# A change to a kernel

A Trainium2 kernel in raw Bass. Each change is traced through the code before it is run; then its result is given, and at the end why.

## The inputs

From the reference program:

~~~python
kernel_name = 'mk_adj_ffn_d1_adj_r2_f0e5ef'
~~~

The reference program's inputs, by name, type and shape:

~~~text
x: float32 [2048, 128]
adj: int32 [2048, 2048]
L0_gnn_positions: float32 [2048, 3]
L0_gnn_curv_feats: float32 [2048, 6]
L0_gnn_W: float32 [128, 128]
L0_gnn_a_l: float32 [8, 16]
L0_gnn_a_r: float32 [8, 16]
L0_gnn_Wc: float32 [8, 6]
L0_gnn_gate: float32 []
L0_ffn_ln1_w: float32 [128]
L0_ffn_ln2_w: float32 [128]
L0_ffn_wq: float32 [128, 128]
L0_ffn_wk: float32 [64, 128]
L0_ffn_wv: float32 [64, 128]
L0_ffn_wo: float32 [128, 128]
L0_ffn_router_w: float32 [8, 128]
L0_ffn_w1: float32 [8, 341, 128]
L0_ffn_w2: float32 [8, 128, 341]
L0_ffn_w3: float32 [8, 341, 128]
~~~

## The kernel

This version passes the check below. Parts that the changes do not touch are left out, as marked.

~~~python
from contextlib import ExitStack
import numpy as np
import concourse.bass as bass
from concourse import mybir
F32 = mybir.dt.float32
F32R = mybir.dt.float32r
BF16 = mybir.dt.bfloat16
I32 = mybir.dt.int32
ALU = mybir.AluOpType
ACT = mybir.ActivationFunctionType
AX = mybir.AxisListType
P = 128
N = 2048
C = 128
NT = N // P
H, D, CF = 8, 16, 6
GI = P // H
GROUPS = N // GI
GPT = P // GI
FR = GI * CF
ER_ROW, CJ_ROW, PAD_ROW, MASK_ROW = FR, FR + H, FR + H + CF, P - GI
HALF = N // 2
LSLOTS = 4
HW = 32
AVG = 4
AVN = AVG * GI
TBANK = [0, 1, 2, 1]
MASKED = 1e9
SLOPE = 0.2
LN_EPS = 1e-5
RMS_EPS = 1e-6
NH, NKV, HD = 4, 2, 32
NREP = NH // NKV
ROPE_BASE = 10000.0
VW = 64
TC = 512
CUT = 1e30
NE, HID = 8, 341
HK = [(0, 128), (128, 128), (256, HID - 256)]
def constants():
    p = np.arange(P)
    c = {}
    c["ident"] = np.eye(P, dtype=np.float32)
    coef = np.zeros((P, P), np.float32)
    i_of, h_of = p // H, p % H
    for r in range(FR):
        coef[r] = 2.0 * (i_of == r // CF)
    for r in range(H):
        coef[ER_ROW + r] = SLOPE / (1 - SLOPE) * (h_of == r)
    coef[CJ_ROW:PAD_ROW] = -1.0
    for r in range(GI):
        coef[MASK_ROW + r] = MASKED * (i_of == r)
    c["coef"] = coef
    gated = np.zeros((P, 2), np.float32)
    gated[:FR, 0] = 1
    gated[CJ_ROW:PAD_ROW, 0] = 1
    gated[:, 1] = 1 - gated[:, 0]
    c["gated"] = gated
    c["headsel"] = (p[:, None] // D == h_of[None, :]).astype(np.float32)
    c["nodesel"] = ((1 - SLOPE) * (i_of[:, None] == np.arange(GI)[None, :])).astype(np.float32)
    inv = 1.0 / ROPE_BASE ** (np.arange(0, HD, 2, dtype=np.float32) / HD)
    freqs = np.outer(np.arange(N, dtype=np.float32), inv)
    emb = np.concatenate([freqs, freqs], axis=-1)
    sign = np.where(np.arange(HD) < HD // 2, -1.0, 1.0).astype(np.float32)
    c["cosT"] = np.tile(np.cos(emb).T, (NH, 1))
    c["sinT"] = np.tile((np.sin(emb) * sign).T, (NH, 1))
    c["causal_ts"] = np.where(p[None, :] > p[:, None], -CUT, 0.0).astype(np.float32)
    c["causal_st"] = c["causal_ts"].T
    c["descend"] = np.tile(np.arange(NE, 0, -1, dtype=np.float32), (P, 1))
    return c
class Names:
    def __init__(self, nc, ctx):
        self.nc, self.ctx = nc, ctx
    def sb(self, name, shape, dt=F32):
        return self.ctx.enter_context(self.nc.sbuf_tensor(name, shape, dt))
    def ps(self, name, shape, dt=F32):
        return self.ctx.enter_context(self.nc.psum_tensor(name, shape, dt))
    def sem(self, name):
        return self.ctx.enter_context(self.nc.semaphore(name))
def chain(engine, semaphore, start=0):
    count = [start]
    def link(instruction):
        instruction.then_inc(semaphore, 1)
        count[0] += 1
        engine.wait_ge(semaphore, count[0])
    return link
def bc(ap, n):
    return ap.rearrange("p (a o) -> p a o", o=1).to_broadcast([ap.shape[0], ap.shape[1], n])
def graph_setup(nc, d, x_sb, values, er08, cj, ci, el08, feat, wlog, ident):
    with ExitStack() as ctx:
        m = Names(nc, ctx)
# ... lines 92 to 117 left out
        def _(sp):
            sp.dma_start(x_sb[:, :, :], d["x"].rearrange("(t p) c -> p t c", p=P)).then_inc(loaded_x, 16)
            for dst, name in ((ident, "ident"), (wt, "WT"), (arl, "a_rl"), (hsel, "headsel"), (nsel, "nodesel"),
                              (val, "curvw"), (coef, "coef"), (gated, "gated"), (ci, "curv_i")):
                sp.dma_start(dst[:, :], d[name]).then_inc(loaded, 16)
            sp.dma_start(gate[:, :], d["gate"].to_broadcast([P, 1])).then_inc(loaded, 16)
            for i in range(GI):
                sp.dma_start(cj[CF * i:CF * i + CF, :], d["curvT"]).then_inc(loaded, 16)
            sp.wait_ge(zeroed, 1)
            for b in range(2):
                sp.dma_start(feat[CJ_ROW:PAD_ROW, b, :], d["curvT"]).then_inc(spread, 16)
            sp.wait_ge(er_done, 4)
            for b in range(2):
                sp.dma_start(feat[ER_ROW:CJ_ROW, b, :], er08[0:H, :]).then_inc(spread, 16)
            sp.wait_ge(spread, 64)
        @block.gpsimd
        def _(pool):
            pool.memset(feat[96:P, :, :], 0.0).then_inc(zeroed, 1)
        @block.vector
        def _(dve):
            link = chain(dve, link_s)
            dve.memset(eps[:, :], LN_EPS).then_inc(fixed, 1)
            link(dve.memset(values[:, :, :, :], 0.0))
            link(dve.memset(values[:, :, :, D:D + 1], 1.0))
            dve.wait_ge(loaded_x, 16)
            link(dve.tensor_reduce(stat[:, 0, :], x_sb[:, :, :], AX.X, ALU.add))
            link(dve.tensor_scalar(stat[:, 1, :], stat[:, 0, :], 1.0 / C, None, ALU.mult))
            dve.tensor_tensor(xc[:, :, :], x_sb[:, :, :], bc(stat[:, 1, :], C), ALU.subtract).then_inc(centred, 1)
            dve.wait_ge(loaded, 16 * (10 + GI))
            for n in range(2):
                dve.tensor_scalar(ar[:, n, :], hsel[:, :], arl[:, n:n + 1], None, ALU.mult).then_inc(ar_ready, 1)
            link(dve.tensor_scalar(gated[:, 0:1], gated[:, 0:1], gate[:, 0:1], None, ALU.mult))
            link(dve.tensor_tensor(gate[:, :], gated[:, 0:1], gated[:, 1:2], ALU.add))
            link(dve.scalar_tensor_tensor(wlog[:, :], val[:, :], gate[:, 0:1], coef[:, :], ALU.mult, ALU.mult))
            dve.wait_ge(squared, 1)
            dve.tensor_reduce(stat[:, 2, :], sq[:, :, :], AX.X, ALU.add).then_inc(var_ready, 1)
            dve.wait_ge(std_ready, 1)
            link(dve.reciprocal(stat[:, 4, :], stat[:, 3, :]))
            dve.tensor_tensor(sq[:, :, :], xc[:, :, :], bc(stat[:, 4, :], C), ALU.mult).then_inc(xn_ready, 1)
            for q in range(4):
                dve.wait_ge(xt_ps, q + 1)
                dve.tensor_copy(xt[:, 512 * q:512 * q + 512], ps[:, q, :]).then_inc(xt_ready, 1)
            for q in range(4):
                dve.wait_ge(h_ps, q + 1)
                dve.tensor_copy(ht[:, 512 * q:512 * q + 512], ps[:, 4 + q, :]).then_inc(h_ready, 1)
            for q in range(4):
                dve.wait_ge(v_ps, q + 1)
                dve.tensor_copy(values[:, 4 * q:4 * q + 4, :, 0:D],
                                ps[:, q, :].rearrange("p (t h e) -> p t h e", t=4, h=H)).then_inc(v_done, 1)
            dve.wait_ge(e_ps, 8)
            dve.tensor_tensor(sq[:, :, :].rearrange("p t (g i) -> p (t g) i", i=GI),
                              ps[:, 0:4, :].rearrange("p q (g i) -> p (q g) i", i=GI),
                              nsel[:, :].rearrange("p (o i) -> p o i", o=1).to_broadcast([P, GROUPS, GI]),
                              ALU.mult).then_inc(el_mul, 1)
            dve.wait_ge(el_mul, 1)
            dve.tensor_reduce(el08[:, :], sq[:, :, :].rearrange("p t (g i) -> p (t g) i", i=GI), AX.X,
                              ALU.add).then_inc(el_done, 1)
        @block.scalar
        def _(act):
            act.wait_ge(centred, 1)
            act.activation(sq[:, :, :], xc[:, :, :], ACT.Square).then_inc(squared, 1)
            act.wait_ge(var_ready, 1)
            act.wait_ge(fixed, 1)
            act.activation(stat[:, 3, :], stat[:, 2, :], ACT.Sqrt, bias=eps[:, 0:1], scale=1.0 / C).then_inc(std_ready, 1)
            for q in range(4):
                act.wait_ge(e_ps, q + 1)
                act.mul(er08[:, 512 * q:512 * q + 512], ps[:, 4 + q, :], 1 - SLOPE).then_inc(er_done, 1)
        @block.tensor
        def _(pe):
            pe.wait_ge(loaded, 16 * (10 + GI))
            pe.wait_ge(xn_ready, 1)
            for q in range(4):
                for k in range(4):
                    mm = pe.transpose(ps[:, q, P * k:P * k + P], sq[:, 4 * q + k, :], ident[:, :])
                mm.then_inc(xt_ps, 1)
            for q in range(4):
                pe.wait_ge(xt_ready, q + 1)
                pe.matmul(ps[:, 4 + q, :], wt[:, :], xt[:, 512 * q:512 * q + 512], start=True, stop=True).then_inc(h_ps, 1)
            for q in range(4):
                for k in range(4):
                    t = 4 * q + k
                    mm = pe.matmul(ps[:, q, P * k:P * k + P], xt[:, P * t:P * t + P], wt[:, :], start=True, stop=True)
                mm.then_inc(v_ps, 1)
            pe.wait_ge(ar_ready, 2)
            pe.wait_ge(h_ready, 4)
            for q in range(4):
                pe.matmul(ps[:, 4 + q, :], ar[:, 0, :], ht[:, 512 * q:512 * q + 512], start=True, stop=True).then_inc(e_ps, 1)
            pe.wait_ge(v_done, 4)
            for q in range(4):
                pe.matmul(ps[:, q, :], ar[:, 1, :], ht[:, 512 * q:512 * q + 512], start=True, stop=True).then_inc(e_ps, 1)
def graph_attention(nc, d, x_sb, values, er08, cj, ci, el08, feat, wlog, ident):
    AHEAD = 2
    with ExitStack() as ctx:
# ... lines 211 to 216 left out
        mx = m.sb("ga_mx", [P, 4, LSLOTS])
# ... lines 218 to 220 left out
        tps = m.ps("ga_tps", [P, 3, 512])
# ... lines 222 to 245 left out
        def tiles(engine, body):
            body(0, True, False)
            with engine.Fori(1, NT - 1) as t:
                body(t, True, True)
            body(NT - 1, False, True)
        def moved(g, q):
            dst = probs_t[:, g // AVG % 2, 4 * q:4 * q + 4, :, GI * (g % AVG):GI * (g % AVG) + GI]
            src = tps[:, TBANK[q], :].rearrange("p (k i h) -> p k h i", k=4, h=H)
            return dst, src
        @block.sync
        def _(sp):
            adj_rows = d["adj"].rearrange("(t p) j -> t p j", p=P)
            def mask_rows(t, g):
                if not (isinstance(t, int) and t == 0 and g < 2):
                    sp.wait_ge(logit_half, 2 * (t * GPT + g - 1))
                sp.dma_start(feat[MASK_ROW:P, g % 2, :], mask[GI * g:GI * g + GI, :]).then_inc(mask_in[g % 2], 16)
            def tile_of_rows(t):
                sp.wait_ge(mask_ready, t + 1)
                if not (isinstance(t, int) and t == NT - 1):
                    nxt = t + 1 if isinstance(t, int) else sp.snap(t + 1)
                    sp.dma_start(adj[:, :], adj_rows[bass.ds(nxt, 1)].rearrange("o p j -> (o p) j")).then_inc(adj_in, 16)
                for g in range(GPT):
                    mask_rows(t, g)
            sp.dma_start(adj[:, :], adj_rows[0]).then_inc(adj_in, 16)
            tile_of_rows(0)
            with sp.Fori(1, NT - 1) as t:
                tile_of_rows(t)
            tile_of_rows(NT - 1)
        @block.vector
        def _(dve):
            def make_mask(t):
                dve.wait_ge(adj_in, 16 * (t + 1))
                if not (isinstance(t, int) and t == 0):
                    for b in range(2):
                        dve.wait_ge(mask_in[b], 16 * (GPT // 2) * t)
                dve.tensor_scalar(mask[:, :], adj[:, :], 0.0, 1.0, ALU.is_gt, ALU.subtract).then_inc(mask_ready, 1)
            def features(t, g):
                first = isinstance(t, int) and t == 0
                if not (first and g < 2):
                    dve.wait_ge(logit_half, 2 * (t * GPT + g - 1))
                col = t * GPT + g
                dve.tensor_scalar(feat[0:FR, g % 2, :], cj[:, :], ci[0:FR, bass.ds(col, 1)], 0.0,
                                  ALU.subtract, ALU.max).then_inc(feat_ready, 1)
            def add_half(t, g, half):
                s = g % LSLOTS
# ... lines 291 to 297 left out
                dve.tensor_tensor_reduce(part, lps[:, 2 * half:2 * half + 2, :].rearrange("p q n -> p (q n)"), part, 1.0,
                                         -3e38 if half == 0 else mx[:, 0, s:s + 1], ALU.add, ALU.max,
                                         mx[:, half, s:s + 1]).then_inc(max_half, 1)
            def shift(t, g):
                s = g % LSLOTS
                dve.wait_ge(max_half, 2 * (t * GPT + g) + 2)
                dve.tensor_scalar(mx[:, 2, s:s + 1], mx[:, 1, s:s + 1], -0.5 * MASKED, None, ALU.is_gt).then_inc(keep_ready, 1)
                dve.wait_ge(keep_ready, t * GPT + g + 1)
                dve.scalar_tensor_tensor(mx[:, 3, s:s + 1], mx[:, 1, s:s + 1], -1.0, mx[:, 2, s:s + 1],
                                         ALU.mult, ALU.mult).then_inc(shift_ready, 1)
            def move(t, g, q):
                dve.wait_ge(turned, 4 * (t * GPT + g) + q + 1)
                if not (isinstance(t, int) and t == 0 and g < 2 * AVG) and g % AVG == 0:
                    dve.wait_ge(av_ready, 2 * t + g // AVG - 1)
                dve.tensor_copy(*moved(g, q)).then_inc(dve_moved, 1)
# ... lines 313 to 324 left out
            for g in range(AHEAD):
# ... lines 326 to 328 left out
                if g == 0:
                    features(0, 2)
            def body(t, ahead, earlier):
                for g in range(GPT):
                    if g == AVG + 1 and earlier:
# ... lines 334 to 350 left out
        def _(act):
            def relu_part(t, g):
                if not (isinstance(t, int) and t == 0 and g < LSLOTS):
                    act.wait_ge(turned, 4 * (t * GPT + g - LSLOTS + 1))
                act.activation(logits[:, g % LSLOTS, :], er08[:, :], ACT.Relu,
                               bias=el08[:, bass.ds(t * GPT + g, 1)]).then_inc(relu_ready, 1)
            def exponent(t, g):
                s = g % LSLOTS
                act.wait_ge(shift_ready, t * GPT + g + 1)
                act.activation(logits[:, s, :], logits[:, s, :], ACT.Exp, bias=mx[:, 3, s:s + 1],
                               scale=mx[:, 2, s:s + 1]).then_inc(probs_ready, 1)
            def move(t, g, q):
                act.wait_ge(turned, 4 * (t * GPT + g) + q + 1)
                if not (isinstance(t, int) and t == 0) and g % AVG == 0:
                    act.wait_ge(av_ready, 2 * t + g // AVG - 1)
                act.copy(*moved(g, q)).then_inc(act_moved, 1)
            def move_av(t, b):
                act.wait_ge(av_ready, 2 * t + b + 1)
                if b == 0 and not (isinstance(t, int) and t == 0):
                    act.wait_ge(out_turned, t)
                act.copy(av_sb[:, :, AVN * b:AVN * b + AVN], av_view).then_inc(av_moved, 1)
            for g in range(AHEAD + 1):
                relu_part(0, g)
            exponent(0, 0)
            def body(t, ahead, earlier):
                for g in range(GPT):
                    if g == AVG and earlier:
                        move_av(t - 1, 1)
                    u, v = divmod(g + 1, GPT)
                    if u == 0 or ahead:
                        exponent(t + u, v)
                    move(t, g, 0)
                    u, v = divmod(g + AHEAD + 1, GPT)
                    if u == 0 or ahead:
                        relu_part(t + u, v)
                    move(t, g, 2)
                    if g == GPT - 1:
                        move_av(t, 0)
            tiles(act, body)
            move_av(NT - 1, 1)
        @block.tensor
        def _(pe):
# ... lines 393 to 434 left out
            def turn_out(t):
                pe.wait_ge(act_moved, 2 * (GPT * t + GPT + AVG + 1) if not (isinstance(t, int) and t == NT - 1) else 2 * GROUPS)
                pe.wait_ge(av_moved, 2 * t + 2)
                for q in range(2):
                    mm = pe.transpose(tps[:, 2, P * q:P * q + P], av_sb[:, q, :], ident[:, :])
                mm.then_inc(out_turned, 1)
            for g in range(AHEAD):
                product(0, g, 0)
                product(0, g, 1)
            def body(t, ahead, earlier):
                for g in range(GPT):
                    u, v = divmod(g + AHEAD, GPT)
# ... lines 447 to 464 left out
            turn_out(NT - 1)
def block_input(nc, d, x_sb, y, ident, qs, ks, vx):
    with ExitStack() as ctx:
        m = Names(nc, ctx)
# ... lines 469 to 472 left out
        ln1 = m.sb("bi_ln1", [P, 1])
        wq = m.sb("bi_wq", [P, 2, NH * HD])
        wk = m.sb("bi_wk", [P, 2, NKV * HD])
        wv = m.sb("bi_wv", [P, NKV * HD])
        cos = m.sb("bi_cos", [P, N])
        sin = m.sb("bi_sin", [P, N])
        rot = m.sb("bi_rot", [P, 2, 2, TC])
        q_hi = m.sb("bi_q_hi", [P, N], F32R)
        q_lo = m.sb("bi_q_lo", [P, N], F32R)
        k_hi = m.sb("bi_k_hi", [NKV * HD, N], F32R)
        k_lo = m.sb("bi_k_lo", [NKV * HD, N], F32R)
        qf = m.sb("bi_qf", [P, N])
        kf = m.sb("bi_kf", [NKV * HD, N])
        ps = m.ps("bi_ps", [P, 8, 512])
        loaded, tables = m.sem("bi_loaded"), m.sem("bi_tables")
# ... lines 488 to 496 left out
        def _(sp):
            sp.dma_start(ln1[:, :], d["ln1"]).then_inc(loaded, 16)
            for k in range(2):
                sp.dma_start(wq[:, k, :], d["wqT"][k]).then_inc(loaded, 16)
                sp.dma_start(wk[:, k, :], d["wkT"][k]).then_inc(loaded, 16)
            sp.dma_start(wv[:, :], d["wvT"]).then_inc(loaded, 16)
            sp.dma_start(cos[:, :], d["cosT"]).then_inc(tables, 16)
            sp.dma_start(sin[:, :], d["sinT"]).then_inc(tables, 16)
            sp.wait_ge(split, 2)
            for g in range(NKV):
                rows = slice(HD * g, HD * g + HD)
                for part, src in enumerate((k_hi, k_hi, k_lo)):
                    sp.dma_start(ks[HD * part:HD * part + HD, g, :].bitcast(F32), src[rows, :].bitcast(F32)).then_inc(stacked, 16)
            sp.wait_ge(split, 4)
            for h in range(NH):
                rows = slice(HD * h, HD * h + HD)
                for part, src in enumerate((q_hi, q_lo, q_hi)):
                    sp.dma_start(qs[HD * part:HD * part + HD, h, :].bitcast(F32), src[rows, :].bitcast(F32)).then_inc(stacked, 16)
            sp.wait_ge(stacked, 16 * 3 * (NKV + NH))
        @block.gpsimd
        def _(pool):
            pool.memset(ks[3 * HD:3 * HD + 1, :, :].bitcast(F32), 1.0).then_inc(fixed, 1)
            pool.wait_ge(fixed, 1)
            pool.memset(vx[:, :, :, :], 0.0).then_inc(fixed, 1)
            pool.wait_ge(fixed, 2)
            pool.memset(vx[:, :, :, HD:HD + 1], 1.0).then_inc(fixed, 1)
        @block.vector
        def _(dve):
            link = chain(dve, link_s)
            link(dve.memset(eps[:, 0:1], LN_EPS))
            link(dve.memset(eps[:, 1:2], RMS_EPS))
            link(dve.tensor_reduce(stat[:, 0, :], x_sb[:, :, :], AX.X, ALU.add))
            link(dve.tensor_scalar(stat[:, 1, :], stat[:, 0, :], 1.0 / C, None, ALU.mult))
            dve.tensor_tensor(y[:, :, :], x_sb[:, :, :], bc(stat[:, 1, :], C), ALU.subtract).then_inc(centred, 1)
            dve.wait_ge(squared, 1)
            dve.tensor_reduce(stat[:, 2, :], sq[:, :, :], AX.X, ALU.add).then_inc(sum_ready, 1)
            dve.wait_ge(std_ready, 1)
            link(dve.reciprocal(stat[:, 4, :], stat[:, 3, :]))
            dve.tensor_tensor(y[:, :, :], y[:, :, :], bc(stat[:, 4, :], C), ALU.mult).then_inc(y_ready, 1)
            dve.wait_ge(squared, 2)
            dve.tensor_reduce(stat[:, 5, :], sq[:, :, :], AX.X, ALU.add).then_inc(sum_ready, 1)
            dve.wait_ge(std_ready, 2)
            link(dve.reciprocal(stat[:, 7, :], stat[:, 6, :]))
            dve.tensor_tensor(sq[:, :, :], y[:, :, :], bc(stat[:, 7, :], C), ALU.mult).then_inc(h_ready, 1)
            dve.wait_ge(loaded, 96)
            for q in range(4):
                dve.wait_ge(ht_ps, q + 1)
                dve.tensor_scalar(ht[:, 512 * q:512 * q + 512], ps[:, q, :], ln1[:, 0:1], None, ALU.mult).then_inc(ht_ready, 1)
            dve.wait_ge(tables, 32)
            for q in range(4):
                cols = slice(512 * q, 512 * q + 512)
                for n, (rows, dst) in enumerate(((NKV * HD, kf), (NH * HD, qf))):
                    bank = 4 * ((q + 1) % 2) + 2 * n
                    u = 2 * q + n
                    dve.wait_ge(qk_ps, u + 1)
                    dve.tensor_tensor(rot[0:rows, n, 0, :], ps[0:rows, bank, :], cos[0:rows, cols], ALU.mult).then_inc(rotated, 1)
                    dve.tensor_tensor(rot[0:rows, n, 1, :], ps[0:rows, bank + 1, :], sin[0:rows, cols], ALU.mult).then_inc(qk_used, 1)
                    dve.wait_ge(rotated, u + 1)
                    dve.wait_ge(qk_used, u + 1)
                    dve.tensor_tensor(dst[:, cols], rot[0:rows, n, 0, :], rot[0:rows, n, 1, :], ALU.add).then_inc(q_done, 1)
                    dve.wait_ge(q_done, u + 1)
            for src, hi, lo in ((kf, k_hi, k_lo), (qf, q_hi, q_lo)):
                last = dve.tensor_copy(hi[:, :], src[:, :]).then_inc(split, 1)
                dve.wait_ge(split, 1 if src is kf else 3)
                dve.tensor_tensor(lo[:, :], src[:, :], hi[:, :].bitcast(F32), ALU.subtract).then_inc(split, 1)
        @block.scalar
        def _(act):
            act.wait_ge(centred, 1)
            act.activation(sq[:, :, :], y[:, :, :], ACT.Square).then_inc(squared, 1)
            act.wait_ge(sum_ready, 1)
            act.activation(stat[:, 3, :], stat[:, 2, :], ACT.Sqrt, bias=eps[:, 0:1], scale=1.0 / C).then_inc(std_ready, 1)
            act.wait_ge(y_ready, 1)
            act.activation(sq[:, :, :], y[:, :, :], ACT.Square).then_inc(squared, 1)
            act.wait_ge(sum_ready, 2)
            act.activation(stat[:, 6, :], stat[:, 5, :], ACT.Sqrt, bias=eps[:, 1:2], scale=1.0 / C).then_inc(std_ready, 1)
            act.wait_ge(fixed, 3)
            for q in range(2):
                act.wait_ge(v_ps, q + 1)
                act.copy(vx[:, 8 * q:8 * q + 8, :, 0:HD],
                         ps[:, 2 * q, :].rearrange("p (t g e) -> p t g e", t=8, g=NKV)).then_inc(v_done, 1)
        @block.tensor
        def _(pe):
            pe.wait_ge(h_ready, 1)
            for q in range(4):
                for k in range(4):
                    mm = pe.transpose(ps[:, q, P * k:P * k + P], sq[:, 4 * q + k, :], ident[:, :])
                mm.then_inc(ht_ps, 1)
            pe.wait_ge(loaded, 96)
            for q in range(4):
                pe.wait_ge(ht_ready, q + 1 if q == 0 else 4)
                for n, w in enumerate((wk, wq)):
                    bank = 4 * ((q + 1) % 2) + 2 * n
                    if q >= 2:
                        pe.wait_ge(qk_used, 2 * (q - 2) + n + 1)
                        pe.wait_ge(rotated, 2 * (q - 2) + n + 1)
                    for r in range(2):
                        mm = pe.matmul(ps[0:w.shape[2], bank + r, :], w[:, r, :], ht[:, 512 * q:512 * q + 512],
                                       start=True, stop=True)
                    mm.then_inc(qk_ps, 1)
            pe.wait_ge(qk_used, 8)
            pe.wait_ge(rotated, 8)
            for q in range(2):
                for k in range(8):
                    t = 8 * q + k
                    mm = pe.matmul(ps[:, 2 * q, 64 * k:64 * k + 64], ht[:, P * t:P * t + P], wv[:, :], start=True, stop=True)
                mm.then_inc(v_ps, 1)
def causal_attention(nc, d, qs, ks, vx, ident, u_sb):
    with ExitStack() as ctx:
        m = Names(nc, ctx)
        probs = m.sb("ca_probs", [P, 3, 2, TC])
        mx = m.sb("ca_mx", [P, NH, NT, 4])
        neg = m.sb("ca_neg", [P, NH, NT])
        negt = m.sb("ca_negt", [2 * NT, NKV, P], F32R)
        identb = m.sb("ca_identb", [P, P], BF16)
        cut = m.sb("ca_cut", [P, 2, P])
        cutb = m.sb("ca_cutb", [P, 2, TC], BF16)
        sps = m.ps("ca_sps", [P, 2, 512])
        tps = m.ps("ca_tps", [P, 2, 2, TC])
        ops = m.ps("ca_ops", [P, 2, TC])
        loaded, fixed, link_s = m.sem("ca_loaded"), m.sem("ca_fixed"), m.sem("ca_link")
        s_ready, s_maxed = m.sem("ca_s_ready"), m.sem("ca_s_maxed")
        neg_ready, neg_turned, neg_copied = m.sem("ca_neg_ready"), m.sem("ca_neg_turned"), m.sem("ca_neg_copied")
        neg_row = m.sem("ca_neg_row")
        t_ready, t_exp = m.sem("ca_t_ready"), m.sem("ca_t_exp")
        pv_done, o_moved = m.sem("ca_pv_done"), m.sem("ca_o_moved")
        block = ctx.enter_context(nc.Block())
        K = 3 * HD
        s_units = [[(h, tt, sc) for h in (2 * g, 2 * g + 1) for tt in range(NT) for sc in range(tt // 4 + 1)]
                   for g in range(NKV)]
        t_units = [[(tc, sj) for tc in range(N // TC) for sj in range(4 * tc + 4)] for g in range(NKV)]
        n_s, n_t = len(s_units[0]), len(t_units[0])
        @block.sync
        def _(sp):
            sp.dma_start(cut[:, 0, :], d["causal_ts"]).then_inc(loaded, 16)
            sp.dma_start(cut[:, 1, :], d["causal_st"]).then_inc(loaded, 16)
            for g in range(NKV):
                sp.wait_ge(neg_copied, g + 1)
                for h in range(2):
                    for t in range(NT):
                        sp.dma_start(qs[K:K + 1, 2 * g + h, P * t:P * t + P].bitcast(F32),
                                     negt[NT * h + t:NT * h + t + 1, g, :].bitcast(F32)).then_inc(neg_row, 16)
        @block.vector
        def _(dve):
            link = chain(dve, link_s)
            dve.wait_ge(loaded, 32)
            dve.tensor_copy(identb[:, :], ident[:, :]).then_inc(fixed, 1)
            link(dve.memset(cutb[:, :, :], 0.0))
            dve.tensor_copy(cutb[:, 0, TC - P:TC], cut[:, 0, :]).then_inc(fixed, 1)
            dve.tensor_copy(cutb[:, 1, 0:P], cut[:, 1, :]).then_inc(fixed, 1)
            link(dve.memset(mx[:, :, :, :], -3e38))
            def maximum(g, i):
                h, tt, sc = s_units[g][i]
                n = g * n_s + i
                w = min(512, P * (tt + 1) - 512 * sc)
                dve.wait_ge(s_ready, n + 1)
                dve.tensor_reduce(mx[:, h, tt, sc:sc + 1], sps[:, n % 2, 0:w], AX.X, ALU.max).then_inc(s_maxed, 1)
            def negate(g):
                dve.wait_ge(s_maxed, (g + 1) * n_s)
                heads = slice(2 * g, 2 * g + 2)
                dve.tensor_reduce(neg[:, heads, :], mx[:, heads, :, :], AX.X, ALU.max, negate=True).then_inc(neg_ready, 1)
                dve.wait_ge(neg_turned, g + 1)
                dve.tensor_copy(negt[:, g, :], sps[0:2 * NT, 0, 0:P]).then_inc(neg_copied, 1)
            def move_out(g, tc):
                dve.wait_ge(pv_done, g * n_t + 2 * (tc + 1) * (tc + 2))
                dve.tensor_copy(u_sb[:, g, TC * tc:TC * tc + TC], ops[:, tc % 2, :]).then_inc(o_moved, 1)
            for i in range(n_s):
                maximum(0, i)
            negate(0)
            for i, (tc, sj) in enumerate(t_units[0]):
                maximum(1, 2 * i)
                maximum(1, 2 * i + 1)
                if sj == 1 and tc:
                    move_out(0, tc - 1)
            negate(1)
            move_out(0, 3)
            for tc in range(4):
                move_out(1, tc)
        @block.scalar
        def _(act):
            for g in range(NKV):
                for i, (tc, sj) in enumerate(t_units[g]):
                    n = g * n_t + i
                    off = max(0, P * sj - TC * tc)
                    act.wait_ge(t_ready, n + 1)
                    if n >= 3:
                        act.wait_ge(pv_done, n - 2)
                    act.activation(probs[:, n % 3, :, off:TC], tps[:, n % 2, :, off:TC], ACT.Exp,
                                   scale=float(np.float32(1) / np.sqrt(np.float32(HD)))).then_inc(t_exp, 1)
        @block.tensor
        def _(pe):
            def by_target(g, i):
                h, tt, sc = s_units[g][i]
                n = g * n_s + i
                w = min(512, P * (tt + 1) - 512 * sc)
                diag = sc == tt // 4
                if n >= 2:
                    pe.wait_ge(s_maxed, n - 1)
                if g and i == 0:
                    pe.wait_ge(neg_copied, g)
                if diag:
                    pe.matmul(sps[:, n % 2, 0:w], identb[:, :], cutb[:, 0, 4 * P - w:4 * P], start=True, stop=False)
                mm = pe.matmul(sps[:, n % 2, 0:w], qs[0:K, h, P * tt:P * tt + P], ks[0:K, g, 512 * sc:512 * sc + w],
                               start=not diag, stop=True)
                mm.then_inc(s_ready, 1)
            def turn_negative(g):
                pe.wait_ge(neg_ready, g + 1)
                pe.transpose(sps[0:2 * NT, 0, 0:P], neg[:, 2 * g:2 * g + 2, :].rearrange("p h t -> p (h t)"),
                             ident[:, :]).then_inc(neg_turned, 1)
            def by_source(g, i):
                tc, sj = t_units[g][i]
                n = g * n_t + i
                off = max(0, P * sj - TC * tc)
                diag = sj >= 4 * tc
                if n >= 2:
                    pe.wait_ge(t_exp, n - 1)
                for h in range(2):
                    if diag:
                        pe.matmul(tps[:, n % 2, h, off:TC], identb[:, :], cutb[:, 1, 0:TC - off], start=True, stop=False)
                    mm = pe.matmul(tps[:, n % 2, h, off:TC], ks[0:K + 1, g, P * sj:P * sj + P],
                                   qs[0:K + 1, 2 * g + h, TC * tc + off:TC * tc + TC], start=not diag, stop=True)
                mm.then_inc(t_ready, 1)
            def values(g, i):
                tc, sj = t_units[g][i]
                n = g * n_t + i
                off = max(0, P * sj - TC * tc)
                last = sj == 4 * tc + 3
                pe.wait_ge(t_exp, n + 1)
                if sj == 0 and 4 * g + tc >= 2:
                    pe.wait_ge(o_moved, 4 * g + tc - 1)
                for h in range(2):
                    mm = pe.matmul(ops[VW * h:VW * h + VW, tc % 2, off:TC], vx[:, sj, g, :], probs[:, n % 3, h, off:TC],
                                   start=(sj == 0), stop=last, skip_group_check=True)
                mm.then_inc(pv_done, 1)
            pe.wait_ge(fixed, 3)
            for i in range(n_s):
                by_target(0, i)
            turn_negative(0)
            for g in range(NKV):
                pe.wait_ge(neg_row, 16 * 2 * NT * (g + 1))
                for i in range(n_t):
                    by_source(g, i)
                    if g == 0:
                        by_target(1, 2 * i)
                        by_target(1, 2 * i + 1)
                    if i:
                        values(g, i - 1)
                values(g, n_t - 1)
                if g == 0:
                    turn_negative(1)
def project(nc, d, y, u_sb):
    with ExitStack() as ctx:
        m = Names(nc, ctx)
        wo = m.sb("pj_wo", [P, 2, 256])
        parts = m.sb("pj_parts", [P, 2, NH, C])
        total = m.sb("pj_total", [P, 2, C])
        rden = m.sb("pj_rden", [P, 2, NH])
        ps = m.ps("pj_ps", [P, 2, NH, 256])
        loaded, made, inverted, scaled, summed, added = (m.sem(f"pj_{n}") for n in
                                                         ("loaded", "made", "inverted", "scaled", "summed", "added"))
        block = ctx.enter_context(nc.Block())
        @block.sync
        def _(sp):
            sp.dma_start(wo[:, :, :], d["woX"]).then_inc(loaded, 16)
        @block.vector
        def _(dve):
            for t in range(NT):
                b = t % 2
                dve.wait_ge(made, t + 1)
                dve.reciprocal(rden[:, b, :], ps[:, b, :, C]).then_inc(inverted, 1)
                dve.wait_ge(inverted, t + 1)
                if t >= 2:
                    dve.wait_ge(summed, t - 1)
                dve.tensor_tensor(parts[:, b, :, :], ps[:, b, :, 0:C], bc(rden[:, b, :], C), ALU.mult).then_inc(scaled, 1)
                dve.wait_ge(scaled, t + 1)
                if t >= 2:
                    dve.wait_ge(added, t - 1)
                dve.tensor_reduce(total[:, b, :], parts[:, b, :, :].rearrange("p h c -> p c h"), AX.X,
                                  ALU.add).then_inc(summed, 1)
                dve.wait_ge(summed, t + 1)
                dve.tensor_tensor(y[:, t, :], y[:, t, :], total[:, b, :], ALU.add).then_inc(added, 1)
        @block.tensor
        def _(pe):
            pe.wait_ge(loaded, 16)
            for t in range(NT):
                if t >= 2:
                    pe.wait_ge(scaled, t - 1)
                for h in range(NH):
                    r = VW * (h % 2)
                    mm = pe.matmul(ps[:, t % 2, 2 * (h % 2) + h // 2, 0:C + 2], u_sb[r:r + VW, h // 2, P * t:P * t + P],
                                   wo[r:r + VW, h // 2, 0:C + 2], start=True, stop=True)
                mm.then_inc(made, 1)
def experts(nc, d, out, x_sb, y, ident):
    UN = len(HK)
    with ExitStack() as ctx:
# ... lines 791 to 804 left out
        w2 = m.sb("ex_w2", [P, 2, UN, C])
        gate = m.sb("ex_gate", [P, 2, TC])
        hid = m.sb("ex_hid", [P, 2, UN, TC])
        aps = m.ps("ex_aps", [P, 2, TC])
        bps = m.ps("ex_bps", [P, 2, TC])
        ops = m.ps("ex_ops", [P, 2, 4, C])
        xps = m.ps("ex_xps", [P, 2, 512])
        loaded, link_s = m.sem("ex_loaded"), m.sem("ex_link")
# ... lines 813 to 823 left out
        NC_ = N // TC
        def pairs(engine, body):
            for b in range(2):
                body(b, b, False)
            with engine.Fori(1, NE // 2) as i:
                for b in range(2):
                    body(2 * i + b, b, True)
        @block.sync
        def _(sp):
            sp.dma_start(ln2[:, :], d["ln2"]).then_inc(loaded, 16)
            sp.dma_start(rw[:, :], d["routerT"]).then_inc(loaded, 16)
            sp.dma_start(desc[:, :], d["descend"]).then_inc(loaded, 16)
            def weights(e, b, earlier):
                if earlier:
                    sp.wait_ge(o_ready, NC_ * (e - 1))
                ex = e if isinstance(e, int) else sp.snap(e)
                one = bass.ds(ex, 1)
                for dst, name in ((w1, "w1T"), (w3, "w3T")):
                    sp.dma_start(dst[:, b, :], d[name][one].rearrange("o c k -> (o c) k")).then_inc(w_in[b], 16)
                for k, (k0, n) in enumerate(HK):
                    sp.dma_start(w2[0:n, b, k, :], d["w2T"][one, k0:k0 + n].rearrange("o k c -> (o k) c")).then_inc(w_in[b], 16)
            pairs(sp, weights)
            out_t = out.rearrange("(t p) c -> p t c", p=P)
            for q in range(NC_):
                sp.wait_ge(combined, 4 * NC_ * (NE - 1) + 4 * (q + 1))
                sp.dma_start(out_t[:, 4 * q:4 * q + 4, :], x_sb[:, 4 * q:4 * q + 4, :]).then_inc(stored, 16)
            sp.wait_ge(stored, 16 * NC_)
        @block.vector
        def _(dve):
            link = chain(dve, link_s)
            link(dve.memset(eps[:, :], RMS_EPS))
            dve.wait_ge(squared, 1)
            dve.tensor_reduce(stat[:, 0, :], sq[:, :, :], AX.X, ALU.add).then_inc(sum_ready, 1)
            dve.wait_ge(std_ready, 1)
            link(dve.reciprocal(stat[:, 2, :], stat[:, 1, :]))
            dve.tensor_tensor(sq[:, :, :], y[:, :, :], bc(stat[:, 2, :], C), ALU.mult).then_inc(f_ready, 1)
            dve.wait_ge(loaded, 48)
            for q in range(4):
                dve.wait_ge(ft_ps, q + 1)
                dve.tensor_scalar(ft[:, 512 * q:512 * q + 512], xps[:, q % 2, :], ln2[:, 0:1], None, ALU.mult).then_inc(ft_ready, 1)
            dve.tensor_tensor(x_sb[:, :, :], x_sb[:, :, :], y[:, :, :], ALU.add).then_inc(x_ready, 1)
            dve.wait_ge(r_ps, 1)
            link(dve.tensor_copy(r[:, 0, :, :], xps[:, 0, 0:NT * NE].rearrange("p (t e) -> p t e", e=NE)))
            link(dve.tensor_reduce(rs[:, 0, :], r[:, 0, :, :], AX.X, ALU.max))
            dve.tensor_tensor(r[:, 1, :, :], r[:, 0, :, :], bc(rs[:, 0, :], NE), ALU.subtract).then_inc(shifted, 1)
            dve.wait_ge(r_exp, 1)
            link(dve.tensor_reduce(rs[:, 1, :], r[:, 2, :, :], AX.X, ALU.add))
            link(dve.reciprocal(rs[:, 2, :], rs[:, 1, :]))
            link(dve.tensor_tensor(pr[:, :, :], r[:, 2, :, :], bc(rs[:, 2, :], NE), ALU.mult))
            marks = desc[:, :].rearrange("p (o e) -> p o e", o=1).to_broadcast([P, NT, NE])
            def first_largest(src, largest, mark, hot):
                link(dve.tensor_reduce(rs[:, largest, :], src, AX.X, ALU.max))
                link(dve.tensor_tensor(r[:, 0, :, :], src, bc(rs[:, largest, :], NE), ALU.is_ge))
                link(dve.tensor_tensor(r[:, 1, :, :], r[:, 0, :, :], marks, ALU.mult))
                link(dve.tensor_reduce(rs[:, mark, :], r[:, 1, :, :], AX.X, ALU.max))
                link(dve.tensor_tensor(r[:, hot, :, :], r[:, 1, :, :], bc(rs[:, mark, :], NE), ALU.is_equal))
            first_largest(pr[:, :, :], 3, 4, 3)
# ... lines 881 to 887 left out
            dve.wait_ge(x_ready, 1)
            def combine(e, tc, no_wait=False):
                dve.wait_ge(o_ready, NC_ * e + tc + 1)
                if not isinstance(e, int) or e:
# ... lines 892 to 913 left out
        def _(act):
            act.activation(sq[:, :, :], y[:, :, :], ACT.Square).then_inc(squared, 1)
            act.wait_ge(sum_ready, 1)
            act.activation(stat[:, 1, :], stat[:, 0, :], ACT.Sqrt, bias=eps[:, 0:1], scale=1.0 / C).then_inc(std_ready, 1)
            act.wait_ge(shifted, 1)
            act.activation(r[:, 2, :, :], r[:, 1, :, :], ACT.Exp).then_inc(r_exp, 1)
            def body(e, b, earlier):
                for tc in range(NC_):
                    for k, (_, n) in enumerate(HK):
                        u = (NC_ * e + tc) * UN + k
                        act.wait_ge(ab_ready, u + 1)
                        if not (isinstance(e, int) and e == 0 and tc * UN + k < 2):
                            act.wait_ge(hid_ready, u - 1)
                        act.activation(gate[0:n, (tc * UN + k) % 2, :], aps[0:n, (tc * UN + k) % 2, :],
                                       ACT.Silu).then_inc(gated, 1)
            pairs(act, body)
        @block.tensor
        def _(pe):
# ... lines 932 to 973 left out
            output(NE - 1, 1, NC_ - 1)
def program(nc, d, out, stop_after=None):
    with ExitStack() as ctx:
        m = Names(nc, ctx)
        x_sb = m.sb("x_sb", [P, NT, C])
        ident = m.sb("ident_sb", [P, P])
# ... lines 980 to 995 left out
            def _(sp):
                sp.dma_start(out.rearrange("(t p) c -> p t c", p=P), x_sb[:, :, :]).then_inc(done, 16)
                sp.wait_ge(done, 16)
# ... lines 999 to 1002 left out
            u_sb = a.sb("u_sb", [P, NKV, N])
# ... lines 1004 to 1012 left out
def lay_out(x, adj, L0_gnn_positions, L0_gnn_curv_feats, L0_gnn_W, L0_gnn_a_l, L0_gnn_a_r, L0_gnn_Wc, L0_gnn_gate,
# ... lines 1014 to 1019 left out
    curvw[:FR] = np.tile(wc.T, (GI, GI))
    curvw[CJ_ROW:PAD_ROW] = np.tile(wc.T, (1, GI))
# ... lines 1022 to 1043 left out
def kernel(**inputs):
# ... lines 1045 to 1048 left out
    aps = {name: nc.dram_tensor(f"in_{name}", a.shape, mybir.dt.from_np(a.dtype), kind="ExternalInput").ap()
           for name, a in arrays.items()}
    out = nc.dram_tensor("out", (N, C), F32, kind="ExternalOutput").ap()
# ... lines 1052 to 1055 left out
~~~

## The check

Each version is built for the chip and then run in the instruction-level simulator with its race detector on. The run must end, and the outputs must be finite and agree with the reference within bounds. A version can fail by a data race, a semaphore race, a deadlock, NaN or inf, wrong values, a read of memory that it has not written, or a refusal by the build. The simulator fills memory that was never written with NaN and refuses most reads of bytes that still belong to an earlier tile. The race detector takes semaphore waits and drains, with what follows from them, as order. Queue order serves between TensorE's matmuls and transposes, except in the row-tile case below; on another engine it does not order a compute instruction's write after an earlier compute instruction's read, whatever the distance. It also counts as data races, when nothing orders them, two engines on one PSUM bank and 32-partition quadrant, reads included; two matmuls from different row tiles of one tiling mode into one bank and quadrant; and two Pool instructions in which different Q7 cores both read or both write the same 16 partitions, the cores being counted from each operand's start partition. A wait on an engine's compute instruction covers its earlier compute instructions. Most reads of SBUF or PSUM bytes last written under another tensor's name are refused, padding included.

## Change 1, to the kernel above

~~~diff
--- before.py
+++ after.py
@@ -35,6 +35,7 @@
 VW = 64
 TC = 512
 CUT = 1e30
+LEAD, RATE = 28, 5
 NE, HID = 8, 341
 HK = [(0, 128), (128, 128), (256, HID - 256)]
 def constants():
@@ -601,12 +602,34 @@
                     mm = pe.matmul(ps[:, 2 * q, 64 * k:64 * k + 64], ht[:, P * t:P * t + P], wv[:, :], start=True, stop=True)
                 mm.then_inc(v_ps, 1)
 def causal_attention(nc, d, qs, ks, vx, ident, u_sb):
+    K = 3 * HD
+    chunks = [(g, tc) for g in range(NKV) for tc in range(N // TC)]
+    tiles_c = TC // P
+    ahead, rows_of = [], {}
+    for c, (g, tc) in enumerate(chunks):
+        for h in (2 * g, 2 * g + 1):
+            for tt in range(tiles_c * tc, tiles_c * tc + tiles_c):
+                for sc in range(tc + 1):
+                    ahead.append((c, h, tt, sc))
+        rows_of[c] = len(ahead)
+    turn_after = {rows_of[c] + 1: c for c in rows_of}
+    steps = []
+    for i, unit in enumerate(ahead):
+        steps.append(unit)
+        if i in turn_after:
+            steps.append((turn_after[i], None, None, None))
+    steps.append((len(chunks) - 1, None, None, None))
+    last_of = {c: max(i for i, u in enumerate(steps) if u[0] == c and u[1] is not None) for c in range(len(chunks))}
+    units = [(c, sj) for c, (g, tc) in enumerate(chunks) for sj in range(tiles_c * (tc + 1))]
+    end_of = {c: max(i for i, u in enumerate(units) if u[0] == c) for c in range(len(chunks))}
+    def due(n):
+        return min(len(steps), LEAD + (RATE * n + 1) // 2)
     with ExitStack() as ctx:
         m = Names(nc, ctx)
         probs = m.sb("ca_probs", [P, 3, 2, TC])
-        mx = m.sb("ca_mx", [P, NH, NT, 4])
-        neg = m.sb("ca_neg", [P, NH, NT])
-        negt = m.sb("ca_negt", [2 * NT, NKV, P], F32R)
+        mx = m.sb("ca_mx", [P, len(chunks), 2, tiles_c, NT // tiles_c])
+        neg = m.sb("ca_neg", [P, len(chunks), 2, tiles_c])
+        negt = m.sb("ca_negt", [2 * tiles_c, len(chunks), P], F32R)
         identb = m.sb("ca_identb", [P, P], BF16)
         cut = m.sb("ca_cut", [P, 2, P])
         cutb = m.sb("ca_cutb", [P, 2, TC], BF16)
@@ -614,27 +637,22 @@
         tps = m.ps("ca_tps", [P, 2, 2, TC])
         ops = m.ps("ca_ops", [P, 2, TC])
         loaded, fixed, link_s = m.sem("ca_loaded"), m.sem("ca_fixed"), m.sem("ca_link")
-        s_ready, s_maxed = m.sem("ca_s_ready"), m.sem("ca_s_maxed")
-        neg_ready, neg_turned, neg_copied = m.sem("ca_neg_ready"), m.sem("ca_neg_turned"), m.sem("ca_neg_copied")
-        neg_row = m.sem("ca_neg_row")
+        s_ready, s_used = m.sem("ca_s_ready"), m.sem("ca_s_used")
+        neg_ready = m.sem("ca_neg_ready")
+        neg_copied = m.sem("ca_neg_copied")
+        neg_row = [m.sem(f"ca_neg_row{c}") for c in range(len(chunks))]
         t_ready, t_exp = m.sem("ca_t_ready"), m.sem("ca_t_exp")
         pv_done, o_moved = m.sem("ca_pv_done"), m.sem("ca_o_moved")
         block = ctx.enter_context(nc.Block())
-        K = 3 * HD
-        s_units = [[(h, tt, sc) for h in (2 * g, 2 * g + 1) for tt in range(NT) for sc in range(tt // 4 + 1)]
-                   for g in range(NKV)]
-        t_units = [[(tc, sj) for tc in range(N // TC) for sj in range(4 * tc + 4)] for g in range(NKV)]
-        n_s, n_t = len(s_units[0]), len(t_units[0])
         @block.sync
         def _(sp):
             sp.dma_start(cut[:, 0, :], d["causal_ts"]).then_inc(loaded, 16)
             sp.dma_start(cut[:, 1, :], d["causal_st"]).then_inc(loaded, 16)
-            for g in range(NKV):
-                sp.wait_ge(neg_copied, g + 1)
+            for c, (g, tc) in enumerate(chunks):
+                sp.wait_ge(neg_copied, c + 1)
                 for h in range(2):
-                    for t in range(NT):
-                        sp.dma_start(qs[K:K + 1, 2 * g + h, P * t:P * t + P].bitcast(F32),
-                                     negt[NT * h + t:NT * h + t + 1, g, :].bitcast(F32)).then_inc(neg_row, 16)
+                    dst = qs[K:K + 1, 2 * g + h, TC * tc:TC * tc + TC]
+                    sp.dma_start(dst.bitcast(F32), negt[tiles_c * h:tiles_c * h + tiles_c, c, :].bitcast(F32)).then_inc(neg_row[c], 16)
         @block.vector
         def _(dve):
             link = chain(dve, link_s)
@@ -643,106 +661,96 @@
             link(dve.memset(cutb[:, :, :], 0.0))
             dve.tensor_copy(cutb[:, 0, TC - P:TC], cut[:, 0, :]).then_inc(fixed, 1)
             dve.tensor_copy(cutb[:, 1, 0:P], cut[:, 1, :]).then_inc(fixed, 1)
-            link(dve.memset(mx[:, :, :, :], -3e38))
-            def maximum(g, i):
-                h, tt, sc = s_units[g][i]
-                n = g * n_s + i
+            link(dve.memset(mx[:, :, :, :, :], -3e38))
+            def take(n):
+                c, h, tt, sc = steps[n]
+                g, tc = chunks[c]
+                dve.wait_ge(s_ready, n + 1)
+                if h is None:
+                    dve.tensor_copy(negt[:, c, :], sps[0:2 * tiles_c, n % 2, 0:P]).then_inc(s_used, 1)
+                    dve.wait_ge(s_used, n + 1)
+                    dve.sem_inc(neg_copied, 1)
+                    return
                 w = min(512, P * (tt + 1) - 512 * sc)
-                dve.wait_ge(s_ready, n + 1)
-                dve.tensor_reduce(mx[:, h, tt, sc:sc + 1], sps[:, n % 2, 0:w], AX.X, ALU.max).then_inc(s_maxed, 1)
-            def negate(g):
-                dve.wait_ge(s_maxed, (g + 1) * n_s)
-                heads = slice(2 * g, 2 * g + 2)
-                dve.tensor_reduce(neg[:, heads, :], mx[:, heads, :, :], AX.X, ALU.max, negate=True).then_inc(neg_ready, 1)
-                dve.wait_ge(neg_turned, g + 1)
-                dve.tensor_copy(negt[:, g, :], sps[0:2 * NT, 0, 0:P]).then_inc(neg_copied, 1)
-            def move_out(g, tc):
-                dve.wait_ge(pv_done, g * n_t + 2 * (tc + 1) * (tc + 2))
-                dve.tensor_copy(u_sb[:, g, TC * tc:TC * tc + TC], ops[:, tc % 2, :]).then_inc(o_moved, 1)
-            for i in range(n_s):
-                maximum(0, i)
-            negate(0)
-            for i, (tc, sj) in enumerate(t_units[0]):
-                maximum(1, 2 * i)
-                maximum(1, 2 * i + 1)
-                if sj == 1 and tc:
-                    move_out(0, tc - 1)
-            negate(1)
-            move_out(0, 3)
-            for tc in range(4):
-                move_out(1, tc)
+                dve.tensor_reduce(mx[:, c, h - 2 * g, tt - tiles_c * tc, sc:sc + 1], sps[:, n % 2, 0:w], AX.X,
+                                  ALU.max).then_inc(s_used, 1)
+                if n == last_of[c]:
+                    dve.wait_ge(s_used, n + 1)
+                    dve.tensor_reduce(neg[:, c, :, :], mx[:, c, :, :, :], AX.X, ALU.max, negate=True).then_inc(neg_ready, 1)
+            def move_out(c):
+                dve.wait_ge(pv_done, end_of[c] + 1)
+                dve.tensor_copy(u_sb[:, chunks[c][0], TC * chunks[c][1]:TC * chunks[c][1] + TC], ops[:, c % 2, :]).then_inc(o_moved, 1)
+            for n in range(due(0)):
+                take(n)
+            for u, (c, sj) in enumerate(units):
+                for n in range(due(u), due(u + 1)):
+                    take(n)
+                if sj == 1 and c:
+                    move_out(c - 1)
+            move_out(len(chunks) - 1)
         @block.scalar
         def _(act):
-            for g in range(NKV):
-                for i, (tc, sj) in enumerate(t_units[g]):
-                    n = g * n_t + i
-                    off = max(0, P * sj - TC * tc)
-                    act.wait_ge(t_ready, n + 1)
-                    if n >= 3:
-                        act.wait_ge(pv_done, n - 2)
-                    act.activation(probs[:, n % 3, :, off:TC], tps[:, n % 2, :, off:TC], ACT.Exp,
-                                   scale=float(np.float32(1) / np.sqrt(np.float32(HD)))).then_inc(t_exp, 1)
+            for u, (c, sj) in enumerate(units):
+                off = max(0, P * sj - TC * chunks[c][1])
+                act.wait_ge(t_ready, u + 1)
+                if u >= 3:
+                    act.wait_ge(pv_done, u - 2)
+                act.activation(probs[:, u % 3, :, off:TC], tps[:, u % 2, :, off:TC], ACT.Exp,
+                               scale=float(np.float32(1) / np.sqrt(np.float32(HD)))).then_inc(t_exp, 1)
         @block.tensor
         def _(pe):
-            def by_target(g, i):
-                h, tt, sc = s_units[g][i]
-                n = g * n_s + i
+            def by_target(n):
+                c, h, tt, sc = steps[n]
+                g, tc = chunks[c]
+                if n >= 2:
+                    pe.wait_ge(s_used, n - 1)
+                if h is None:
+                    pe.wait_ge(neg_ready, c + 1)
+                    pe.transpose(sps[0:2 * tiles_c, n % 2, 0:P], neg[:, c, :, :].rearrange("p h t -> p (h t)"),
+                                 ident[:, :]).then_inc(s_ready, 1)
+                    return
                 w = min(512, P * (tt + 1) - 512 * sc)
-                diag = sc == tt // 4
-                if n >= 2:
-                    pe.wait_ge(s_maxed, n - 1)
-                if g and i == 0:
-                    pe.wait_ge(neg_copied, g)
+                diag = sc == tc
                 if diag:
-                    pe.matmul(sps[:, n % 2, 0:w], identb[:, :], cutb[:, 0, 4 * P - w:4 * P], start=True, stop=False)
-                mm = pe.matmul(sps[:, n % 2, 0:w], qs[0:K, h, P * tt:P * tt + P], ks[0:K, g, 512 * sc:512 * sc + w],
-                               start=not diag, stop=True)
-                mm.then_inc(s_ready, 1)
-            def turn_negative(g):
-                pe.wait_ge(neg_ready, g + 1)
-                pe.transpose(sps[0:2 * NT, 0, 0:P], neg[:, 2 * g:2 * g + 2, :].rearrange("p h t -> p (h t)"),
-                             ident[:, :]).then_inc(neg_turned, 1)
-            def by_source(g, i):
-                tc, sj = t_units[g][i]
-                n = g * n_t + i
+                    pe.matmul(sps[:, n % 2, 0:w], identb[:, :], cutb[:, 0, TC - w:TC], start=True, stop=False)
+                pe.matmul(sps[:, n % 2, 0:w], qs[0:K, h, P * tt:P * tt + P], ks[0:K, g, 512 * sc:512 * sc + w],
+                          start=not diag, stop=True).then_inc(s_ready, 1)
+            def by_source(u):
+                c, sj = units[u]
+                g, tc = chunks[c]
                 off = max(0, P * sj - TC * tc)
-                diag = sj >= 4 * tc
-                if n >= 2:
-                    pe.wait_ge(t_exp, n - 1)
+                diag = sj >= tiles_c * tc
+                if u >= 2:
+                    pe.wait_ge(t_exp, u - 1)
+                if sj == 0:
+                    pe.wait_ge(neg_row[c], 32)
                 for h in range(2):
                     if diag:
-                        pe.matmul(tps[:, n % 2, h, off:TC], identb[:, :], cutb[:, 1, 0:TC - off], start=True, stop=False)
-                    mm = pe.matmul(tps[:, n % 2, h, off:TC], ks[0:K + 1, g, P * sj:P * sj + P],
+                        pe.matmul(tps[:, u % 2, h, off:TC], identb[:, :], cutb[:, 1, 0:TC - off], start=True, stop=False)
+                    mm = pe.matmul(tps[:, u % 2, h, off:TC], ks[0:K + 1, g, P * sj:P * sj + P],
                                    qs[0:K + 1, 2 * g + h, TC * tc + off:TC * tc + TC], start=not diag, stop=True)
                 mm.then_inc(t_ready, 1)
-            def values(g, i):
-                tc, sj = t_units[g][i]
-                n = g * n_t + i
+            def values(u):
+                c, sj = units[u]
+                g, tc = chunks[c]
                 off = max(0, P * sj - TC * tc)
-                last = sj == 4 * tc + 3
-                pe.wait_ge(t_exp, n + 1)
-                if sj == 0 and 4 * g + tc >= 2:
-                    pe.wait_ge(o_moved, 4 * g + tc - 1)
+                pe.wait_ge(t_exp, u + 1)
+                if sj == 0 and c >= 2:
+                    pe.wait_ge(o_moved, c - 1)
                 for h in range(2):
-                    mm = pe.matmul(ops[VW * h:VW * h + VW, tc % 2, off:TC], vx[:, sj, g, :], probs[:, n % 3, h, off:TC],
-                                   start=(sj == 0), stop=last, skip_group_check=True)
+                    mm = pe.matmul(ops[VW * h:VW * h + VW, c % 2, off:TC], vx[:, sj, g, :], probs[:, u % 3, h, off:TC],
+                                   start=(sj == 0), stop=(u == end_of[c]), skip_group_check=True)
                 mm.then_inc(pv_done, 1)
             pe.wait_ge(fixed, 3)
-            for i in range(n_s):
-                by_target(0, i)
-            turn_negative(0)
-            for g in range(NKV):
-                pe.wait_ge(neg_row, 16 * 2 * NT * (g + 1))
-                for i in range(n_t):
-                    by_source(g, i)
-                    if g == 0:
-                        by_target(1, 2 * i)
-                        by_target(1, 2 * i + 1)
-                    if i:
-                        values(g, i - 1)
-                values(g, n_t - 1)
-                if g == 0:
-                    turn_negative(1)
+            for n in range(due(0)):
+                by_target(n)
+            for u in range(len(units)):
+                by_source(u)
+                for n in range(due(u), due(u + 1)):
+                    by_target(n)
+                if u:
+                    values(u - 1)
+            values(len(units) - 1)
 def project(nc, d, y, u_sb):
     with ExitStack() as ctx:
         m = Names(nc, ctx)
~~~

### Trace

1. Hunks in order.
   - Constants: `LEAD, RATE = 28, 5`.
   - New lists in `causal_attention`: `chunks`, `ahead`, `rows_of`, `turn_after`, `steps`, `last_of`, `units`, `end_of`, `due`.
   - Tiles: `mx`, `neg` and `negt` are reshaped by chunk.
   - Semaphores: `s_used` replaces `s_maxed`, `neg_turned` goes, and `neg_row` becomes eight.
   - Sync: two row DMAs per chunk, in place of 32 per group.
   - Vector: `take`, `move_out(c)` and a new interleave.
   - Scalar: renumbered by `u`.
   - Tensor: `by_target(n)` includes the transposes, `by_source` waits on `neg_row[c]`, and there is a new loop.

2. The lists by hand. There are 8 chunks. Each has 8(tc+1) row units, so `rows_of` is 8, 24, 48, 80, 88, 104, 128, 160. `turn_after` keys are 9, 25, 49, 81, 89, 105, 129, 161. Key 161 never occurs among i = 0..159, and the final append supplies chunk 7. The transposes stand at steps 10, 27, 52, 85, 94, 111, 136, 167, and `len(steps)` is 168. Each chunk turns exactly once. `last_of[0]` is 7 and `last_of[7]` is 166. `units` has 80 entries, with chunk starts 0, 4, 12, 24, 40, 44, 52, 64.

3. Could `by_source` at a chunk's first unit wait for a transpose that TensorE has not yet issued? Steps below `due(u)` precede `by_source(u)`. The values are due(0)=28 over 10, due(4)=38 over 27, due(12)=58 over 52, due(24)=88 over 85, due(40)=128 over 94, due(44)=138 over 111, due(52)=158 over 136, and due(64)=168 over 167. The tightest is chunk 3, with two steps to spare. Every turn has been issued by then.

4. Does `min` cut off work? The cap is reached at u=56, where 28+281//2 = 168. So trip u=55 covers steps 166 and 167, and both engines run the same ranges. Nothing is skipped or repeated.

5. Slots of `sps`. Step n writes bank n%2 after `pe.wait_ge(s_used, n - 1)`, which means `take(n-2)` completed. Every take, row or turn, increments `s_used` once. For n=2 the wait is 1, for n=10 it is 9, and for n=167 it is 166. DVE reads bank n%2 only after `s_ready` n+1, and each step increments that once, on its last TensorE instruction. TensorE may meanwhile write only the other bank. There is no collision.

6. The transpose waits `neg_ready` c+1. For chunk 0, DVE produces it in `take(7)` after `wait_ge(s_used, 8)`, so all reduces into `mx` have landed. For chunk 7, step 166 is taken before 167, and TensorE issues 166 before waiting, so there is no cycle. `neg[:, c]` is a separate region per chunk, so a later negate does not touch one being read.

7. Is `neg` fully written? `mx[:, c]` is [P,2,4,4], preset to -3e38 with a link wait. Its indices are h-2g in 0..1, tt-4tc in 0..3 and sc up to tc, at most 3. The reduction yields [P,2,4], which the transpose reads as [P,8] into `sps[0:8, n%2, 0:128]`. The memset now names four free dims. SBUF operands take partitions apart from the step and count pairs of a 4-D layout, as the Trainium skill's SBUF page describes, and the region is contiguous besides.

8. `negt` copy and `dve.sem_inc(neg_copied, 1)`. A bare sequencer increment could fire before the copy completes, a hazard the Trainium skill's PSUM page describes for a trailing nop. Here `dve.wait_ge(s_used, n + 1)` stands between, and the copy itself makes `s_used` reach n+1. So the increment follows completion. Sync waits c+1 with DVE as the only incrementer.

9. The row DMAs. Source `negt[4h:4h+4, c, :]` is [4,128]. Destination `qs[96:97, 2g+h, 512tc:512tc+512]` is [1,512]. Element counts agree, and source order is tile major then p, matching column 512tc+128t+p. Partitions on both sides come from dim 0. The shapes differ as written; whether the builder demands equal shapes is not printed, and the Trainium skill does not say. It stays a modest build risk. Each DMA adds 16, `neg_row[c]` is separate per chunk, and `wait_ge(neg_row[c], 32)` is the full total, so partial completions cannot satisfy it.

10. Who else touches row 96 of `qs`? `by_target` reads `qs[0:K]`, partitions 0..95, so the late DMAs do not overlap it. `by_source` reads `qs[0:K + 1]` only in chunk columns 512tc+off..512tc+512 for the group's two heads. Those columns are the ones waited for. The ones row of `ks` is set in `block_input`, unchanged.

11. `tps` and `probs`. `by_source(u)` waits `t_exp` u-1, so exp(u-2) has left bank pair u%2. ACT waits `pv_done` u-2, so values(u-3) has released slot u%3. At u=3 that is `pv_done` 1. `values(u)` waits `t_exp` u+1. The counts match the old ones with n replaced by u, since the old n ran 0..79 in the same order.

12. `ops`. Chunk c writes bank c%2, and c=4g+tc gives the same parity as tc%2. `values` at the first unit of c≥2 waits `o_moved` c-1, which is `move_out(c-2)`. For c=2, u=12, that is `o_moved` 1, given when DVE passes u=5. For c=7 it is 6, given when DVE passes u=53. `move_out(c-1)` waits `end_of[c-1]+1`: 4 for chunk 0, 80 for chunk 7. It reads the bank TensorE is not writing.

13. Can the interleave lock? At u=5, DVE takes steps due(5)=41 to due(6)-1=42, then waits `pv_done` 4. values(3) is issued in TensorE trip 4, after steps 38..40, which DVE took in its own trip 4. ACT's exp(3) waits only `pv_done` 1. For c=4, DVE at u=41 takes 130..133 and then needs `pv_done` 40. values(39) is in TensorE trip 40, past steps 128..129, already taken. In the last trips no steps remain, and after the loop `values(79)` meets `move_out(7)`. Each wait points backwards.

14. Arithmetic and masks. `diag = sc == tc` equals the old tt//4 test. `TC - w` equals 4P-w. `sj >= tiles_c * tc` is unchanged in value, and `stop=(u == end_of[c])` is the old last. Maxima cover the same sources, so results should be the same.

15. Space and semaphores. `mx` stays 1024 bytes and `neg` 256. `negt` grows from 1024 to 4096 bytes per partition, which is small. PSUM is 2+4+2 = 8 banks, unchanged. About six more semaphores are live in this function, which is few.

16. Weighing. No order, count or index was found broken. The riskiest new access is TensorE's read of `qs` row 96 chunk by chunk, while later chunks' DMAs still write that row. It is closed by `pe.wait_ge(neg_row[c], 32)` together with the chunk-limited columns. The residual doubt is build acceptance of the [4,128] to [1,512] DMA. The forecast is a pass.

Verdict before the run: it passes the check (chance of passing: 82 in 100).

### Result

The version passed the check.

## Why change 1 passed

A near version failed with a semaphore race:

~~~text
SemaphoreRace: SP (I-3207) increments semaphore 170:ca_neg_row from 32 to 48 and is not ordered after PE (I-3936)'s wait for it >= 32, which can be met by SP (I-3204) (incremented it to 16), SP (I-3205) (incremented it to 32) and also by SP (I-3205) (incremented it to 32) and this update: on hardware the wait may pass after either.
~~~

From that version to this one:

~~~diff
--- before.py
+++ after.py
@@ -641,5 +641,5 @@
         neg_ready = m.sem("ca_neg_ready")
         neg_copied = m.sem("ca_neg_copied")
-        neg_row = m.sem("ca_neg_row")
+        neg_row = [m.sem(f"ca_neg_row{c}") for c in range(len(chunks))]
         t_ready, t_exp = m.sem("ca_t_ready"), m.sem("ca_t_exp")
         pv_done, o_moved = m.sem("ca_pv_done"), m.sem("ca_o_moved")
@@ -653,5 +653,5 @@
                 for h in range(2):
                     dst = qs[K:K + 1, 2 * g + h, TC * tc:TC * tc + TC]
-                    sp.dma_start(dst.bitcast(F32), negt[tiles_c * h:tiles_c * h + tiles_c, c, :].bitcast(F32)).then_inc(neg_row, 16)
+                    sp.dma_start(dst.bitcast(F32), negt[tiles_c * h:tiles_c * h + tiles_c, c, :].bitcast(F32)).then_inc(neg_row[c], 16)
         @block.vector
         def _(dve):
@@ -724,5 +724,5 @@
                     pe.wait_ge(t_exp, u - 1)
                 if sj == 0:
-                    pe.wait_ge(neg_row, 32 * (c + 1))
+                    pe.wait_ge(neg_row[c], 32)
                 for h in range(2):
                     if diag:
~~~

The change could most easily have broken at TensorE's first read of `qs` row 96 for a chunk. That row is filled by two DMAs while SP may already be sending a later chunk's.

Chunk 1's turn is step 27 and `due(0)` is 28. SP's third DMA therefore needs only `neg_copied` 2, which DVE can give before TensorE passes its chunk 0 wait in `by_source(0)`. SP does not wait for that wait before it.

In the near version all chunks shared `neg_row`. The message names exactly this: SP's increment from 32 to 48 is not ordered after PE's wait for >= 32. The deciding rule is the message's: an increment that could help meet a wait, and that the wait did not count, must be ordered after the wait or after the increments it counted. Here it is ordered after neither, as SP does not wait for `neg_row` either.

The Trainium skill's DMA page gives the chip's reason. A DMA's 16 comes from engines finishing independently, so a later DMA's early increments can fill the count while an earlier one is still landing.

In the passing version `neg_row[c]` receives only chunk c's two DMAs, and `pe.wait_ge(neg_row[c], 32)` asks for their whole total. No other increment can meet it. The columns read, `TC * tc + off:TC * tc + TC`, are inside what those two DMAs wrote. The near version on a chip: not run.

The trace in hindsight. The forecast was right. Step 9 decided it: one semaphore per chunk, waited for at its full 32.

Step 13 has three slips. "DVE at u=41 takes 130..133": due(41) is 131 and due(42) is 133, so it takes 131..132. "past steps 128..129": trip 40 covers 128..130. "exp(3) waits only `pv_done` 1": it also waits `t_ready` 4, from `by_source(3)` one trip earlier. The conclusion of no cycle survives all three. Step 3 slips too: by its own figures chunk 7, due(64)=168 over 167, has no step to spare, fewer than chunk 3's two. Its turn is still issued in trip 55, before `by_source(64)`, so that conclusion also stands.

The pass settles step 9's doubt whether the build takes the [4,128] to [1,512] DMA, as well as step 7's five-dimensional memset, in build and simulator. No step rested on left-out lines.

To carry over. When a bulk transfer is split into chunks whose DMAs run ahead of the consumer, check that each wait's semaphore receives only the DMAs it waits for, or that later increments are ordered after the wait or after the increments it counts.
